# A change to a kernel

A Trainium2 kernel in raw Bass. Each change is traced through the code before it is run; then its result is given, and at the end why.

## The inputs

From the reference program:

~~~python
kernel_name = 'mk_dlrm_tower_d1_rec_r8_ef8a60'
~~~

The reference program's inputs, by name, type and shape:

~~~text
dense_ctx: float32 [2048, 16]
ids: int32 [2048, 32]
tbl_0: float32 [125000, 64]
tbl_1: float32 [12500, 64]
tbl_2: float32 [12500, 64]
tbl_3: float32 [1250, 64]
tbl_4: float32 [1250, 64]
tbl_5: float32 [125000, 64]
tbl_6: float32 [12500, 64]
tbl_7: float32 [12500, 64]
tbl_8: float32 [1000, 64]
tbl_9: float32 [125000, 64]
tbl_10: float32 [12500, 64]
tbl_11: float32 [12500, 64]
tbl_12: float32 [1000, 64]
tbl_13: float32 [1000, 64]
tbl_14: float32 [1250, 64]
tbl_15: float32 [12500, 64]
tbl_16: float32 [1000, 64]
tbl_17: float32 [12500, 64]
tbl_18: float32 [1250, 64]
tbl_19: float32 [1000, 64]
tbl_20: float32 [1000, 64]
tbl_21: float32 [1250, 64]
tbl_22: float32 [1000, 64]
tbl_23: float32 [1250, 64]
tbl_24: float32 [1000, 64]
tbl_25: float32 [1250, 64]
tbl_26: float32 [1000, 64]
tbl_27: float32 [1000, 64]
tbl_28: float32 [1000, 64]
tbl_29: float32 [1250, 64]
tbl_30: float32 [1250, 64]
tbl_31: float32 [1000, 64]
W_top1: float32 [512, 512]
b_top1: float32 [512]
W_top2: float32 [512, 256]
b_top2: float32 [256]
W_top3: float32 [256, 1]
L0_rec_kernel: float32 [64, 496, 64]
~~~

## The kernel

This version passes the check below.

~~~python
from contextlib import ExitStack
import concourse.bass as bass
from concourse import mybir
F32 = mybir.dt.float32
F32R = mybir.dt.float32r
I32 = mybir.dt.int32
ALU = mybir.AluOpType
ACT = mybir.ActivationFunctionType
B, F, E = 2048, 32, 64
DENSE, H1, H2 = 16, 512, 256
P = 128
N = 512
CHUNKS = B // N
TILES = N // P
PAIRS = F // 2
X_SLOTS = PAIRS - 1
AC_SLOT, AD_SLOT = X_SLOTS, X_SLOTS + 1
FOURS = F // 4
SLOTS = X_SLOTS + 2
def group_list():
    special = {m: [(4 * m + 1, AC_SLOT, m), (4 * m + 2, AD_SLOT, m)] for m in range(FOURS)}
    groups = [(3, 0, None)] + special[0] + [(2, 2, None), (3, 2, None), (4, 0, None), (5, 0, None)]
    for j in range(6, F):
        if j % 4 == 2:
            groups += [(j, k, None) for k in range(2)] + special[j // 4]
            groups += [(j, k, None) for k in range(2, j // 2 - 1)]
        else:
            groups += [(j, k, None) for k in range(j // 2)]
    kept = [(F - 5, k, None) for k in range(PAIRS - 3 - KEPT, PAIRS - 3)]
    groups = [g for g in groups if g not in kept]
    at = groups.index((F - 2, 0, None))
    groups.remove(special[FOURS - 1][0])
    groups[at:at] = [special[FOURS - 1][0]] + kept
    soon = [(F - 1, k, None) for k in range(3)]
    groups = [g for g in groups if g not in soon]
    at = groups.index((F - 2, EARLY_LAST, None))
    return groups[:at] + soon + groups[at:]
KEPT = 8
EARLY_LAST = 7
def slot_of(group):
    return group[1]
def field_pairs(group):
    j, s, m = group
    if m is None:
        return (2 * s, j), (2 * s + 1, j)
    return (4 * m, j), (4 * m + (2 if s == AC_SLOT else 3), j)
GROUPS = group_list()
DUOS = len(GROUPS) // 2
QUADS = len(GROUPS) // 4
DUO = [sorted(GROUPS[2 * d:2 * d + 2], key=slot_of) for d in range(DUOS)]
Z_QUADS = P // 8
Z_BANKS = -(-QUADS // Z_QUADS)
SUM_ROWS = 2 * (QUADS - (Z_BANKS - 1) * Z_QUADS)
PIECE = 1024
PIECE_GROUPS = PIECE // (2 * E)
PIECES = len(GROUPS) // PIECE_GROUPS
STAGES, LATE_STAGES = 4, 2
EARLY = PIECES - STAGES
BORROWED_SLOT = X_SLOTS - LATE_STAGES * PIECE // N
ROW_RING = 4
HALF_RING = 4
def half_slots():
    slots = {}
    for j in range(1, F):
        if j % 4 >= 2 and j < F - 2:
            slots[j] = j % 4 - 2
        elif j < 20:
            slots[j] = 3 - j % 4
        else:
            slots[j] = 2 + j % 2
    return slots
HALF_SLOT = half_slots()
def predecessor(j):
    here = [i for i in range(1, j) if HALF_SLOT[i] == HALF_SLOT[j]]
    if here:
        return here[-1], 0
    return [i for i in range(1, F) if HALF_SLOT[i] == HALF_SLOT[j]][-1], 1
def stage_of(p):
    if p < EARLY:
        return p % STAGES, p // STAGES + 1
    return STAGES + (p - EARLY) % LATE_STAGES, (p - EARLY) // LATE_STAGES + 1
def duos_where(test):
    return [d for d in range(DUOS) if any(test(g) for g in DUO[d])]
FIRST_DUO = {q: duos_where(lambda g: g[0] // 2 == q and g[2] is None)[0] for q in range(1, PAIRS)}
FIRST_DUO[0] = 0
FIRST_OF = {j: duos_where(lambda g: g[0] == j and g[1] >= 3 or g[0] == j < F - 1)[0] for j in range(1, F)}
LAST_MOVING = {j: duos_where(lambda g: g[0] == j)[-1] for j in range(1, F)}
LAST_READ = {s: duos_where(lambda g: slot_of(g) == s)[-1] for s in range(X_SLOTS)}
SPECIAL_DUO = {m: duos_where(lambda g: g[2] == m)[-1] for m in range(FOURS)}
PIECES_BY = {q: min(PIECES, -(-PIECES * (q + 1) // (BORROWED_SLOT - 1))) for q in range(PAIRS)}
def split_schedule():
    at = {}
    for q in range(2, PAIRS):
        first = FIRST_DUO[q]
        places = [predecessor(2 * q + h) for h in range(2)]
        free = max([LAST_MOVING[i] + 1 for i, last_chunk in places if not last_chunk] or [0])
        even = free + 2 + free % 2
        at[2 * q] = even if even < first else first - 1
        at[2 * q + 1] = min(at[2 * q] + 2, first)
    return at
SPLIT_BEFORE = split_schedule()
TURN_BEFORE = {q: 0 if q < 4 else max(FIRST_DUO[q - 2], SPLIT_BEFORE[2 * q - 3]) for q in range(2, PAIRS)}
TURN_BEFORE[3] = 1
NEXT_SPLIT = {LAST_MOVING[F - 2] + 2: 1, LAST_MOVING[F - 2] + 5: 2, LAST_MOVING[F - 2] + 6: 3}
NEXT_TURN = {max(FIRST_DUO[PAIRS - 2], SPLIT_BEFORE[F - 3]): 0, SPLIT_BEFORE[F - 1]: 1, LAST_MOVING[F - 2] + 3: 2}
COPY_BEFORE = {kb: DUO[2 * (Z_QUADS * (kb + 1) + 1)][-1][0] // 2 + 2 for kb in range(Z_BANKS - 1)}
def z_rows():
    rows, dense = [], 0
    for kb in range(Z_BANKS):
        for r in range(P):
            column_tile, s, half = r // 32, r % 32 // 2, r % 2
            quad = kb * Z_QUADS + s
            if quad < QUADS:
                group = DUO[2 * quad + column_tile // 2][column_tile % 2]
                rows.append(field_pairs(group)[half])
            else:
                rows.append(dense)
                dense += 1
    return rows
def dlrm_tower(nc, ids, tables, pair_kernel, dense, w1, b1, w2, b2, w3, z_dram, out):
    with ExitStack() as ctx:
        def psum(name, shape):
            return ctx.enter_context(nc.psum_tensor(name, shape, F32))
        def sem(name):
            return ctx.enter_context(nc.semaphore(name))
        place = [-(-nc.sbuf_base // 32) * 32]
        def sb(name, shape, dt, at=place):
            width = 4
            for s in shape[1:]:
                width *= s
            t = nc.alloc_sbuf_tensor_at(name, shape, dt, offset=at[0])
            at[0] += -(-width // 32) * 32
            return t
        kernel_at = place[0]
        freed = [place[0]]
        kernel_sb = sb("kernel_sb", [P, len(GROUPS), 2 * E], F32R)
        staged = [nc.alloc_sbuf_tensor_at(f"staged{i}", [P, PIECE], F32, offset=kernel_at + (EARLY + i) * 4 * PIECE)
                  for i in range(STAGES)]
        multiplier = sb("multiplier", [P, SLOTS, N], F32)
        rows = sb("rows", [P, ROW_RING, TILES, 2, E], F32)
        halves = sb("halves", [P, HALF_RING, 2, N], F32R)
        products = sb("products", [P, 4, 2, N], F32)
        sums = sb("sums", [P, N], F32)
        idx = sb("idx", [P, TILES, F], I32)
        identity = sb("identity", [P, P], F32)
        selector = sb("selector", [P, 62], F32)
        w1_sb = sb("w1_sb", [P, 4, H1], F32, freed)
        w2_sb = sb("w2_sb", [P, 4, H2], F32, freed)
        w3_sb = sb("w3_sb", [P, 2], F32, freed)
        b1_sb = sb("b1_sb", [P, 4], F32, freed)
        b2_sb = sb("b2_sb", [P, 2], F32, freed)
        z_sb = sb("z_sb", [P, CHUNKS, Z_BANKS, N], F32, freed)
        h1_sb = sb("h1_sb", [P, 2, 4, N], F32, freed)
        h2_sb = sb("h2_sb", [P, 2, 2, N], F32, freed)
        y_sb = sb("y_sb", [1, B], F32, freed)
        freed_duo = -(-(freed[0] - kernel_at) // (4 * 2 * E * 2))
        y_ps = [psum(f"y_ps{i}", [P, 2, N]) for i in range(2)]
        sum_ps = [psum(f"sum_ps{i}", [P, N]) for i in range(2)]
        turned = [psum(f"turned{i}", [P, N]) for i in range(2)]
        ids_landed = sem("ids_landed")
        rows_landed = [sem(f"rows_landed{i}") for i in range(ROW_RING)]
        pool_passed = sem("pool_passed")
        identity_cleared = sem("identity_cleared")
        identity_made = sem("identity_made")
        selector_cleared = sem("selector_cleared")
        selector_made = sem("selector_made")
        kernel_landed = [sem(f"kernel_landed{i}") for i in range(STAGES + LATE_STAGES)]
        kernel_high = sem("kernel_high")
        kernel_split = sem("kernel_split")
        pair_turned = sem("pair_turned")
        pair_stored = sem("pair_stored")
        special_stored = sem("special_stored")
        field_split = sem("field_split")
        field_ready = sem("field_ready")
        duo_ready = sem("duo_ready")
        duo_multiplied = sem("duo_multiplied")
        quad_summed = sem("quad_summed")
        bank_copied = sem("bank_copied")
        bank_spilled = sem("bank_spilled")
        dense_placed = sem("dense_placed")
        weights_landed = sem("weights_landed")
        z_landed = [sem(f"z_landed{c}") for c in range(CHUNKS)]
        h1_ready = sem("h1_ready")
        h1_kept = sem("h1_kept")
        h2_ready = sem("h2_ready")
        h2_kept = sem("h2_kept")
        y_ready = sem("y_ready")
        y_kept = sem("y_kept")
        out_written = sem("out_written")
        SPILLED = (Z_BANKS - 1 + 4) * 16
        def loaded(p, lo, hi):
            stage = stage_of(p)[0]
            if stage < STAGES:
                return staged[stage][lo:hi, :]
            at = BORROWED_SLOT + (stage - STAGES) * PIECE // N
            return multiplier[lo:hi, at:at + PIECE // N, :].rearrange("p s n -> p (s n)")
        def kept(p, lo, hi):
            return kernel_sb[lo:hi, p * PIECE_GROUPS:(p + 1) * PIECE_GROUPS, :].rearrange("p g e -> p (g e)")
        block = ctx.enter_context(nc.Block())
        @block.gpsimd
        def _(pool):
            nc.gpsimd.memset(identity[:], 0.0).then_inc(identity_cleared, 1)
            pool.wait_ge(identity_cleared, 1)
            nc.gpsimd.affine_select(out=identity[:], in_=identity[:], compare_op=ALU.not_equal, fill=1.0, base=0,
                                    pattern=[[-1, P]], channel_multiplier=1).then_inc(identity_made, 1)
            def gather(c, first):
                if not first:
                    for s in range(ROW_RING):
                        pool.wait_ge(rows_landed[s], c * (PAIRS // ROW_RING) * 2 * TILES * 16)
                        pool.sem_inc(pool_passed, 1)
                src = ids[:, 0] if first else ids[:, bass.ds(c, 1)].rearrange("p o t f -> p (o t) f")
                pool.dma_start(idx[:], src).then_inc(ids_landed, 16)
                pool.wait_ge(ids_landed, c * 16 + 16)
                pool.sem_inc(pool_passed, 1)
                for q in range(PAIRS):
                    if not first or q >= ROW_RING:
                        pool.wait_ge(pair_turned, c * PAIRS + (q - ROW_RING + 1))
                        pool.sem_inc(pool_passed, 1)
                    for h in range(2):
                        j = 2 * q + h
                        for t in range(TILES):
                            pool.indirect_dma_start(rows[:, q % ROW_RING, t, h, :], None, tables[j],
                                                    bass.IndirectOffsetOnAxis(ap=idx[:, t, j:j + 1], axis=0)
                                                    ).then_inc(rows_landed[q % ROW_RING], 16)
            gather(0, True)
            with pool.Fori(1, CHUNKS) as c:
                gather(c, False)
        @block.sync
        def _(sp):
            for p in range(PIECES):
                stage, uses = stage_of(p)
                if uses > 1:
                    sp.wait_ge(kernel_split, p + 1 - (STAGES if p < EARLY else LATE_STAGES))
                for half in range(2):
                    sp.dma_start(loaded(p, half * E, half * E + E), pair_kernel[p]).then_inc(kernel_landed[stage], 16)
            for q in range(4):
                sp.dma_start(z_dram[Z_BANKS - 1, q * 32 + SUM_ROWS:q * 32 + 32, :],
                             dense[q * 4:q * 4 + 4, :]).then_inc(dense_placed, 16)
            def spill(c, kb):
                sp.wait_ge(bank_copied, c * Z_BANKS + kb + 1)
                if kb < Z_BANKS - 1:
                    sp.dma_start(z_dram[kb, :, bass.ds(c * N, N)], sums[:]).then_inc(bank_spilled, 16)
                else:
                    for q in range(4):
                        sp.dma_start(z_dram[kb, q * 32:q * 32 + SUM_ROWS, bass.ds(c * N, N)],
                                     sums[q * 32:q * 32 + SUM_ROWS, :]).then_inc(bank_spilled, 16)
            for kb in range(Z_BANKS - 1):
                spill(0, kb)
            with sp.Fori(1, CHUNKS) as c:
                spill(c - 1, Z_BANKS - 1)
                for kb in range(Z_BANKS - 1):
                    spill(c, kb)
            sp.wait_ge(duo_ready, (CHUNKS - 1) * DUOS + freed_duo)
            for dst, src in ((w1_sb, w1), (w2_sb, w2), (w3_sb, w3), (b1_sb, b1), (b2_sb, b2)):
                sp.dma_start(dst[:], src).then_inc(weights_landed, 16)
            sp.wait_ge(dense_placed, 4 * 16)
            for c in range(CHUNKS):
                if c == CHUNKS - 1:
                    spill(c, Z_BANKS - 1)
                sp.wait_ge(bank_spilled, (c + 1) * SPILLED)
                sp.dma_start(z_sb[:, c], z_dram[:, :, c * N:c * N + N].rearrange("k p n -> p k n")).then_inc(z_landed[c], 16)
            sp.wait_ge(y_kept, CHUNKS)
            sp.dma_start(out, y_sb[:]).then_inc(out_written, 16)
            sp.wait_ge(out_written, 16)
        @block.tensor
        def _(pe):
            def turn(c, q, first):
                pe.wait_ge(rows_landed[q % ROW_RING], (c * (PAIRS // ROW_RING) + q // ROW_RING + 1) * 2 * TILES * 16)
                if q >= 2:
                    pe.wait_ge(field_split, c * (F - 1) + 2 * q - 3)
                elif not first:
                    pe.wait_ge(field_split, (c - 1) * (F - 1) + F - 3 + 2 * q)
                for t in range(TILES):
                    last = nc.tensor.transpose(turned[q % 2][:, t * P:(t + 1) * P],
                                               rows[:, q % ROW_RING, t].rearrange("p h e -> p (h e)"), identity[:])
                last.then_inc(pair_turned, 1)
            def bilinear(c, d, first):
                if not first or d >= 2:
                    pe.wait_ge(duo_multiplied, c * DUOS + d - 1)
                for bank, group in enumerate(DUO[d]):
                    for half in range(2):
                        last = nc.tensor.matmul(y_ps[d % 2][:, bank, :], kernel_sb[:, GROUPS.index(group), :],
                                                halves[:, HALF_SLOT[group[0]], half, :],
                                                start=(half == 0), stop=(half == 1))
                last.then_inc(duo_ready, 1)
            def add_up(c, quad, first):
                pe.wait_ge(duo_multiplied, c * DUOS + 2 * quad + 2)
                kb, s = quad // Z_QUADS, quad % Z_QUADS
                if s == 0 and not (first and kb < 2):
                    pe.wait_ge(bank_copied, c * Z_BANKS + kb - 1)
                for q in range(4):
                    last = nc.tensor.matmul(sum_ps[kb % 2][32 * q:32 * q + 32, :], selector[:, 30 - 2 * s:62 - 2 * s],
                                            products[:, (2 * quad + q // 2) % 4, q % 2, :],
                                            start=(s == 0), stop=(s == Z_QUADS - 1 or quad == QUADS - 1))
                last.then_inc(quad_summed, 1)
            def chunk(c, first):
                if first:
                    pe.wait_ge(identity_made, 1)
                    turn(c, 0, first)
                    turn(c, 1, first)
                pieces, fields = 0, 0
                for d in range(DUOS):
                    if d in NEXT_TURN and first:
                        turn(c + 1, NEXT_TURN[d], False)
                    elif d in NEXT_TURN:
                        with pe.If(c < CHUNKS - 1):
                            turn(c + 1, NEXT_TURN[d], False)
                    for q in range(2 if first else 3, PAIRS):
                        if TURN_BEFORE[q] == d:
                            turn(c, q, first)
                    if max(g[0] for g in DUO[d]) > fields:
                        fields = max(g[0] for g in DUO[d])
                        pe.wait_ge(field_ready, c * (F - 1) + fields)
                    if first and d * 2 // PIECE_GROUPS + 1 > pieces:
                        pieces = d * 2 // PIECE_GROUPS + 1
                        pe.wait_ge(kernel_split, pieces)
                    bilinear(c, d, first)
                    if d % 2 and d > 2:
                        add_up(c, d // 2 - 1, first)
                    elif d == 0 and not first:
                        add_up(c - 1, QUADS - 1, False)
            chunk(0, True)
            with pe.Fori(1, CHUNKS) as c:
                chunk(c, False)
            add_up(CHUNKS - 1, QUADS - 1, False)
            def layer1(c):
                pe.wait_ge(z_landed[c], 16)
                for n in range(4):
                    if c:
                        pe.wait_ge(h1_kept, (c - 1) * 4 + n + 1)
                    else:
                        pe.wait_ge(duo_multiplied, CHUNKS * DUOS)
                    for kb in range(4):
                        last = nc.tensor.matmul(y_ps[n // 2][:, n % 2, :], w1_sb[:, kb, n * P:n * P + P],
                                                z_sb[:, c, kb, :], start=(kb == 0), stop=(kb == 3))
                    last.then_inc(h1_ready, 1)
            def layer2(c):
                pe.wait_ge(h1_kept, 4 * c + 4)
                for n in range(2):
                    if c:
                        pe.wait_ge(h2_kept, (c - 1) * 2 + n + 1)
                    else:
                        pe.wait_ge(bank_copied, CHUNKS * Z_BANKS)
                    for kb in range(4):
                        last = nc.tensor.matmul(sum_ps[n][:], w2_sb[:, kb, n * P:n * P + P], h1_sb[:, c % 2, kb, :],
                                                start=(kb == 0), stop=(kb == 3))
                    last.then_inc(h2_ready, 1)
            def layer3(c):
                pe.wait_ge(h2_kept, 2 * c + 2)
                if c >= 2:
                    pe.wait_ge(y_kept, c - 1)
                for kb in range(2):
                    last = nc.tensor.matmul(turned[c % 2][0:1, :], w3_sb[:, kb:kb + 1], h2_sb[:, c % 2, kb, :],
                                            start=(kb == 0), stop=(kb == 1))
                last.then_inc(y_ready, 1)
            pe.wait_ge(weights_landed, 5 * 16)
            for step in range(CHUNKS + 2):
                if step < CHUNKS:
                    layer1(step)
                if 1 <= step <= CHUNKS:
                    layer2(step - 1)
                if step >= 2:
                    layer3(step - 2)
        @block.scalar
        def _(act):
            def kernel_piece_high(p):
                stage, uses = stage_of(p)
                act.wait_ge(kernel_landed[stage], uses * 32)
                if p >= EARLY:
                    act.wait_ge(kernel_split, EARLY)
                nc.scalar.activation(kept(p, 0, P), loaded(p, 0, P), ACT.Copy).then_inc(kernel_high, 1)
            def copy(dst, src):
                return nc.scalar.activation(dst, src, ACT.Copy)
            def half(h):
                return slice(h * E, h * E + E)
            def store(c, q, first):
                act.wait_ge(pair_turned, c * PAIRS + q + 1)
                bank = turned[q % 2]
                if q == X_SLOTS:
                    special(c, q // 2, bank, first)
                for h in range(2):
                    j = 2 * q + h
                    if j:
                        before, last_chunk = predecessor(j)
                        if not last_chunk:
                            act.wait_ge(duo_ready, c * DUOS + LAST_MOVING[before] + 1)
                        elif not first:
                            act.wait_ge(duo_ready, (c - 1) * DUOS + LAST_MOVING[before] + 1)
                        last = copy(halves[half(h), HALF_SLOT[j], 0, :], bank[half(h), :])
                if q < X_SLOTS:
                    if not first:
                        act.wait_ge(duo_multiplied, (c - 1) * DUOS + LAST_READ[q] + 1)
                    elif q == BORROWED_SLOT:
                        act.wait_ge(kernel_split, PIECES)
                    last = copy(multiplier[:, q, :], bank[:])
                last.then_inc(pair_stored, 1)
            def special(c, m, cd, first):
                if m:
                    act.wait_ge(duo_multiplied, c * DUOS + SPECIAL_DUO[m - 1] + 1)
                elif not first:
                    act.wait_ge(duo_multiplied, (c - 1) * DUOS + SPECIAL_DUO[FOURS - 1] + 1)
                copy(multiplier[half(0), AC_SLOT:AD_SLOT + 1, :],
                     multiplier[half(0), 2 * m, :].unsqueeze(1).broadcast_to([E, 2, N]))
                copy(multiplier[half(1), AC_SLOT, :], cd[half(0), :])
                copy(multiplier[half(1), AD_SLOT, :], cd[half(1), :]).then_inc(special_stored, 1)
            def twin(c, q, first):
                act.wait_ge(pair_stored, c * PAIRS + q + 1)
                fields = [(h, 2 * q + h) for h in range(2) if 2 * q + h]
                for h, j in fields:
                    copy(halves[half(1 - h), HALF_SLOT[j], 0, :], halves[half(h), HALF_SLOT[j], 0, :].bitcast(F32))
                if q % 2 and q < X_SLOTS:
                    special(c, q // 2, multiplier[:, q, :], first)
                for h, j in fields:
                    act.wait_ge(field_split, c * (F - 1) + j)
                    copy(halves[half(1 - h), HALF_SLOT[j], 1, :],
                         halves[half(h), HALF_SLOT[j], 1, :].bitcast(F32)).then_inc(field_ready, 1)
            def copy_bank(c, kb, first):
                act.wait_ge(quad_summed, c * QUADS + min(Z_QUADS * (kb + 1), QUADS))
                if not first or kb:
                    act.wait_ge(bank_spilled, c * SPILLED + kb * 16)
                nc.scalar.activation(sums[:], sum_ps[kb % 2][:], ACT.Copy).then_inc(bank_copied, 1)
            def chunk(c, first):
                for q in range(PAIRS):
                    if first:
                        for p in range(PIECES_BY[q - 1] if q else 0, PIECES_BY[q]):
                            kernel_piece_high(p)
                    for kb in range(Z_BANKS - 1):
                        if COPY_BEFORE[kb] == q:
                            copy_bank(c, kb, first)
                    store(c, q, first)
                    twin(c, q, first)
                    if q == 2 and not first:
                        copy_bank(c - 1, Z_BANKS - 1, False)
                for kb in range(Z_BANKS - 1):
                    if COPY_BEFORE[kb] >= PAIRS:
                        copy_bank(c, kb, first)
            chunk(0, True)
            with act.Fori(1, CHUNKS) as c:
                chunk(c, False)
            copy_bank(CHUNKS - 1, Z_BANKS - 1, False)
            def keep1(c):
                if c >= 2:
                    act.wait_ge(h2_ready, 2 * (c - 1))
                for n in range(4):
                    act.wait_ge(h1_ready, 4 * c + n + 1)
                    nc.scalar.activation(h1_sb[:, c % 2, n, :], y_ps[n // 2][:, n % 2, :], ACT.Relu,
                                         bias=b1_sb[:, n:n + 1]).then_inc(h1_kept, 1)
            def keep2(c):
                if c >= 2:
                    act.wait_ge(y_ready, c - 1)
                for n in range(2):
                    act.wait_ge(h2_ready, 2 * c + n + 1)
                    nc.scalar.activation(h2_sb[:, c % 2, n, :], sum_ps[n][:], ACT.Relu,
                                         bias=b2_sb[:, n:n + 1]).then_inc(h2_kept, 1)
            act.wait_ge(weights_landed, 5 * 16)
            for step in range(CHUNKS + 1):
                if step < CHUNKS:
                    keep1(step)
                if step >= 1:
                    keep2(step - 1)
        @block.vector
        def _(dve):
            nc.vector.memset(selector[:], 0.0).then_inc(selector_cleared, 1)
            dve.wait_ge(selector_cleared, 1)
            nc.vector.memset(selector[0:E, 30:31], 1.0).then_inc(selector_made, 1)
            nc.vector.memset(selector[E:P, 31:32], 1.0).then_inc(selector_made, 1)
            def kernel_piece_low(p):
                dve.wait_ge(kernel_high, p + 1)
                nc.vector.tensor_tensor(kept(p, E, P), loaded(p, E, P), kept(p, E, P).bitcast(F32),
                                        ALU.subtract).then_inc(kernel_split, 1)
            def split(c, j):
                dve.wait_ge(pair_stored, c * PAIRS + j // 2 + 1)
                at = slice(j % 2 * E, j % 2 * E + E)
                nc.vector.tensor_tensor(halves[at, HALF_SLOT[j], 1, :], turned[j // 2 % 2][at, :],
                                        halves[at, HALF_SLOT[j], 0, :].bitcast(F32), ALU.subtract).then_inc(field_split, 1)
            def multiply(c, d, first):
                if not first or d >= 4:
                    dve.wait_ge(quad_summed, c * QUADS + d // 2 - 1)
                dve.wait_ge(duo_ready, c * DUOS + d + 1)
                s0, s1 = (slot_of(g) for g in DUO[d])
                if s0 == s1:
                    for bank in range(2):
                        last = nc.vector.tensor_tensor(products[:, d % 4, bank, :], y_ps[d % 2][:, bank, :],
                                                       multiplier[:, s0, :], ALU.mult)
                else:
                    last = nc.vector.tensor_tensor(products[:, d % 4], y_ps[d % 2][:],
                                                   multiplier[:, s0:s1 + 1:s1 - s0, :], ALU.mult)
                last.then_inc(duo_multiplied, 1)
            def chunk(c, first):
                def split_next(j):
                    if first and (j % 2 == 0 or j == 1):
                        q = j // 2
                        for p in range(PIECES_BY[q - 1] if q else 0, PIECES_BY[q]):
                            kernel_piece_low(p)
                    split(c, j)
                if first:
                    for j in range(1, 4):
                        split_next(j)
                pairs, fours = 0, 0
                for d in range(DUOS):
                    if d in NEXT_SPLIT and first:
                        split(c + 1, NEXT_SPLIT[d])
                    elif d in NEXT_SPLIT:
                        with dve.If(c < CHUNKS - 1):
                            split(c + 1, NEXT_SPLIT[d])
                    for j in range(4, F):
                        if SPLIT_BEFORE[j] == d:
                            split_next(j)
                    for _, s, m in DUO[d]:
                        if m is None and s + 1 > pairs:
                            pairs = s + 1
                            dve.wait_ge(pair_stored, c * PAIRS + pairs)
                        elif m is not None and m + 1 > fours:
                            fours = m + 1
                            dve.wait_ge(special_stored, c * FOURS + fours)
                    multiply(c, d, first)
            chunk(0, True)
            with dve.Fori(1, CHUNKS) as c:
                chunk(c, False)
            for c in range(CHUNKS):
                dve.wait_ge(y_ready, c + 1)
                nc.vector.tensor_copy(y_sb[:, c * N:c * N + N], turned[c % 2][0:1, :]).then_inc(y_kept, 1)
def kernel(**inputs):
    import numpy as np
    import concourse.bacc as bacc
    from concourse.bass_utils import run_bass_kernel_spmd
    pair_number = {}
    for i in range(F):
        for j in range(i + 1, F):
            pair_number[i, j] = len(pair_number)
    ids = np.ascontiguousarray(np.asarray(inputs["ids"]).reshape(CHUNKS, TILES, P, F).transpose(2, 0, 1, 3))
    by_pair = np.asarray(inputs["L0_rec_kernel"]).transpose(1, 0, 2)
    k = np.stack([by_pair[pair_number[i, j]] if i < j else by_pair[pair_number[j, i]].T
                  for g in GROUPS for i, j in field_pairs(g)], axis=1).reshape(E, PIECES, PIECE)
    pair_kernel = np.ascontiguousarray(k.transpose(1, 0, 2))
    pairs = len(pair_number)
    w1_rows = [pair_number[min(r), max(r)] if isinstance(r, tuple) else pairs + r for r in z_rows()]
    w1 = np.ascontiguousarray(np.asarray(inputs["W_top1"])[w1_rows].reshape(4, P, H1).transpose(1, 0, 2))
    w2 = np.ascontiguousarray(np.asarray(inputs["W_top2"]).reshape(4, P, H2).transpose(1, 0, 2))
    w3 = np.ascontiguousarray(np.asarray(inputs["W_top3"]).reshape(2, P).T)
    b1 = np.ascontiguousarray(np.asarray(inputs["b_top1"]).reshape(4, P).T)
    b2 = np.ascontiguousarray(np.asarray(inputs["b_top2"]).reshape(2, P).T)
    dense = np.ascontiguousarray(np.asarray(inputs["dense_ctx"]).T)
    arrays = {"ids": ids, "pair_kernel": pair_kernel, "dense": dense, "w1": w1, "b1": b1, "w2": w2, "b2": b2, "w3": w3}
    for f in range(F):
        arrays[f"tbl_{f}"] = np.ascontiguousarray(inputs[f"tbl_{f}"])
    nc = bacc.Bacc("TRN2", target_bir_lowering=False, num_devices=1)
    ap = {n: nc.dram_tensor(n + "_dram", a.shape, mybir.dt.from_np(a.dtype), kind="ExternalInput").ap()
          for n, a in arrays.items()}
    z_dram = nc.dram_tensor("z_dram", (Z_BANKS, P, B), F32, kind="Internal").ap()
    out = nc.dram_tensor("out_dram", (1, B), F32, kind="ExternalOutput").ap()
    dlrm_tower(nc, ap["ids"], [ap[f"tbl_{f}"] for f in range(F)], ap["pair_kernel"], ap["dense"], ap["w1"], ap["b1"],
               ap["w2"], ap["b2"], ap["w3"], z_dram, out)
    r = run_bass_kernel_spmd(nc, [{n + "_dram": a for n, a in arrays.items()}], core_ids=[0])
    return r.results[0]["out_dram"].reshape(B, 1)
~~~

## The check

Each version is built for the chip and then run in the instruction-level simulator with its race detector on. The run must end, and the outputs must be finite and agree with the reference within bounds. A version can fail by a data race, a semaphore race, a deadlock, NaN or inf, wrong values, a read of memory that it has not written, or a refusal by the build. The simulator fills memory that was never written with NaN and refuses most reads of bytes that still belong to an earlier tile.

## Change 1, to the kernel above

~~~diff
--- before.py
+++ after.py
@@ -19,24 +19,27 @@
 SLOTS = X_SLOTS + 2
 def group_list():
     special = {m: [(4 * m + 1, AC_SLOT, m), (4 * m + 2, AD_SLOT, m)] for m in range(FOURS)}
-    groups = [(3, 0, None)] + special[0] + [(2, 2, None), (3, 2, None), (4, 0, None), (5, 0, None)]
-    for j in range(6, F):
+    groups = [(3, 0, None), (2, 2, None), (3, 2, None), (2, 3, None), (3, 3, None)] + special[0]
+    groups += [(4, 0, None), (5, 0, None), (4, 4, None), (5, 4, None)] + special[1]
+    groups += [(7, 2, None), (6, 0, None), (7, 0, None), (6, 4, None), (7, 4, None)]
+    groups += [(j, k, None) for k in (0, 1, 6) for j in (8, 9)]
+    for j in range(10, F):
         if j % 4 == 2:
             groups += [(j, k, None) for k in range(2)] + special[j // 4]
             groups += [(j, k, None) for k in range(2, j // 2 - 1)]
         else:
-            groups += [(j, k, None) for k in range(j // 2)]
+            groups += [(j, k, None) for k in range(j // 2) if not (j // 2 == 6 and k == 4)]
     kept = [(F - 5, k, None) for k in range(PAIRS - 3 - KEPT, PAIRS - 3)]
     groups = [g for g in groups if g not in kept]
+    groups.remove(special[FOURS - 1][0])
     at = groups.index((F - 2, 0, None))
-    groups.remove(special[FOURS - 1][0])
     groups[at:at] = [special[FOURS - 1][0]] + kept
-    soon = [(F - 1, k, None) for k in range(3)]
+    soon = [(F - 1, k, None) for k in range(4)]
     groups = [g for g in groups if g not in soon]
     at = groups.index((F - 2, EARLY_LAST, None))
     return groups[:at] + soon + groups[at:]
 KEPT = 8
-EARLY_LAST = 7
+EARLY_LAST = 5
 def slot_of(group):
     return group[1]
 def field_pairs(group):
@@ -81,28 +84,41 @@
     return STAGES + (p - EARLY) % LATE_STAGES, (p - EARLY) // LATE_STAGES + 1
 def duos_where(test):
     return [d for d in range(DUOS) if any(test(g) for g in DUO[d])]
-FIRST_DUO = {q: duos_where(lambda g: g[0] // 2 == q and g[2] is None)[0] for q in range(1, PAIRS)}
-FIRST_DUO[0] = 0
-FIRST_OF = {j: duos_where(lambda g: g[0] == j and g[1] >= 3 or g[0] == j < F - 1)[0] for j in range(1, F)}
+FIRST_MOVING = {j: duos_where(lambda g: g[0] == j)[0] for j in range(1, F)}
 LAST_MOVING = {j: duos_where(lambda g: g[0] == j)[-1] for j in range(1, F)}
 LAST_READ = {s: duos_where(lambda g: slot_of(g) == s)[-1] for s in range(X_SLOTS)}
 SPECIAL_DUO = {m: duos_where(lambda g: g[2] == m)[-1] for m in range(FOURS)}
-PIECES_BY = {q: min(PIECES, -(-PIECES * (q + 1) // (BORROWED_SLOT - 1))) for q in range(PAIRS)}
+STEPS = [(2, 3), (1,)] + [(2 * q, 2 * q + 1) for q in range(2, PAIRS)]
+RANK = {j: r + 1 for r, j in enumerate(j for step in STEPS for j in step)}
+FIRST_USE = {q: duos_where(lambda g: g[0] // 2 == q or g[1] == q)[0] for q in range(PAIRS)}
+FIRST_DUO = {q: min(FIRST_MOVING[2 * q], FIRST_MOVING[2 * q + 1]) for q in range(2, PAIRS)}
+FIRST_DUO[PAIRS - 1] = FIRST_MOVING[F - 2]
 def split_schedule():
     at = {}
     for q in range(2, PAIRS):
+        free = max([0] + [LAST_MOVING[i] + 1 for i, last_chunk in map(predecessor, (2 * q, 2 * q + 1))
+                          if not last_chunk])
+        even = free + 1 + (free + 1) % 2
         first = FIRST_DUO[q]
-        places = [predecessor(2 * q + h) for h in range(2)]
-        free = max([LAST_MOVING[i] + 1 for i, last_chunk in places if not last_chunk] or [0])
-        even = free + 2 + free % 2
-        at[2 * q] = even if even < first else first - 1
-        at[2 * q + 1] = min(at[2 * q] + 2, first)
+        at[2 * q] = even if even < first else max(min(free, first), min(even, first - 1))
+        at[2 * q + 1] = max(at[2 * q], min(at[2 * q] + 2, FIRST_MOVING[2 * q + 1] - 1))
     return at
 SPLIT_BEFORE = split_schedule()
-TURN_BEFORE = {q: 0 if q < 4 else max(FIRST_DUO[q - 2], SPLIT_BEFORE[2 * q - 3]) for q in range(2, PAIRS)}
-TURN_BEFORE[3] = 1
-NEXT_SPLIT = {LAST_MOVING[F - 2] + 2: 1, LAST_MOVING[F - 2] + 5: 2, LAST_MOVING[F - 2] + 6: 3}
-NEXT_TURN = {max(FIRST_DUO[PAIRS - 2], SPLIT_BEFORE[F - 3]): 0, SPLIT_BEFORE[F - 1]: 1, LAST_MOVING[F - 2] + 3: 2}
+TURN_BEFORE = {q: FIRST_DUO[q - 3] if q > 5 else q - 4 for q in range(4, PAIRS)}
+FIRST_TURN = {q: max(FIRST_USE[q - 1], FIRST_USE[q] - 3) for q in range(4, PAIRS)}
+NEXT_TURN = {FIRST_DUO[PAIRS - 2]: 0, SPLIT_BEFORE[F - 1] + 1: 1, LAST_READ[0] + 3: 2, LAST_READ[0] + 4: 3}
+NEXT_SPLIT = {LAST_READ[0] + 4: 2, LAST_READ[0] + 6: 3, DUOS - 1: 1}
+LAST_PIECES = BORROWED_SLOT - 2
+PIECES_BY = {q: min(PIECES, -(-PIECES * q // LAST_PIECES)) for q in range(2, PAIRS)}
+def piece_schedule():
+    at = {}
+    for q in range(3, PAIRS):
+        start, end = SPLIT_BEFORE[2 * q - 1] + 1, SPLIT_BEFORE[2 * q + 1] + 1
+        pieces = range(PIECES_BY[q - 1], PIECES_BY[q])
+        for n, p in enumerate(pieces):
+            at[p] = start + n * (end - start) // len(pieces)
+    return at
+PIECE_BEFORE = piece_schedule()
 COPY_BEFORE = {kb: DUO[2 * (Z_QUADS * (kb + 1) + 1)][-1][0] // 2 + 2 for kb in range(Z_BANKS - 1)}
 def z_rows():
     rows, dense = [], 0
@@ -170,6 +186,7 @@
         pair_turned = sem("pair_turned")
         pair_stored = sem("pair_stored")
         special_stored = sem("special_stored")
+        field_high = sem("field_high")
         field_split = sem("field_split")
         field_ready = sem("field_ready")
         duo_ready = sem("duo_ready")
@@ -266,10 +283,10 @@
         def _(pe):
             def turn(c, q, first):
                 pe.wait_ge(rows_landed[q % ROW_RING], (c * (PAIRS // ROW_RING) + q // ROW_RING + 1) * 2 * TILES * 16)
-                if q >= 2:
-                    pe.wait_ge(field_split, c * (F - 1) + 2 * q - 3)
-                elif not first:
-                    pe.wait_ge(field_split, (c - 1) * (F - 1) + F - 3 + 2 * q)
+                if q == 1 and not first:
+                    pe.wait_ge(field_split, c * (F - 1))
+                elif q >= 2 or not first:
+                    pe.wait_ge(pair_stored, c * X_SLOTS + max(q - 1, 0))
                 for t in range(TILES):
                     last = nc.tensor.transpose(turned[q % 2][:, t * P:(t + 1) * P],
                                                rows[:, q % ROW_RING, t].rearrange("p h e -> p (h e)"), identity[:])
@@ -296,8 +313,8 @@
             def chunk(c, first):
                 if first:
                     pe.wait_ge(identity_made, 1)
-                    turn(c, 0, first)
-                    turn(c, 1, first)
+                    for q in range(4):
+                        turn(c, q, first)
                 pieces, fields = 0, 0
                 for d in range(DUOS):
                     if d in NEXT_TURN and first:
@@ -305,11 +322,11 @@
                     elif d in NEXT_TURN:
                         with pe.If(c < CHUNKS - 1):
                             turn(c + 1, NEXT_TURN[d], False)
-                    for q in range(2 if first else 3, PAIRS):
-                        if TURN_BEFORE[q] == d:
+                    for q, before in (FIRST_TURN if first else TURN_BEFORE).items():
+                        if before == d:
                             turn(c, q, first)
-                    if max(g[0] for g in DUO[d]) > fields:
-                        fields = max(g[0] for g in DUO[d])
+                    if max(RANK[g[0]] for g in DUO[d]) > fields:
+                        fields = max(RANK[g[0]] for g in DUO[d])
                         pe.wait_ge(field_ready, c * (F - 1) + fields)
                     if first and d * 2 // PIECE_GROUPS + 1 > pieces:
                         pieces = d * 2 // PIECE_GROUPS + 1
@@ -375,60 +392,77 @@
                 return slice(h * E, h * E + E)
             def store(c, q, first):
                 act.wait_ge(pair_turned, c * PAIRS + q + 1)
-                bank = turned[q % 2]
-                if q == X_SLOTS:
-                    special(c, q // 2, bank, first)
-                for h in range(2):
-                    j = 2 * q + h
-                    if j:
-                        before, last_chunk = predecessor(j)
-                        if not last_chunk:
-                            act.wait_ge(duo_ready, c * DUOS + LAST_MOVING[before] + 1)
-                        elif not first:
-                            act.wait_ge(duo_ready, (c - 1) * DUOS + LAST_MOVING[before] + 1)
-                        last = copy(halves[half(h), HALF_SLOT[j], 0, :], bank[half(h), :])
-                if q < X_SLOTS:
-                    if not first:
-                        act.wait_ge(duo_multiplied, (c - 1) * DUOS + LAST_READ[q] + 1)
-                    elif q == BORROWED_SLOT:
-                        act.wait_ge(kernel_split, PIECES)
-                    last = copy(multiplier[:, q, :], bank[:])
-                last.then_inc(pair_stored, 1)
-            def special(c, m, cd, first):
+                if not first:
+                    act.wait_ge(duo_multiplied, (c - 1) * DUOS + LAST_READ[q] + 1)
+                elif q == BORROWED_SLOT:
+                    act.wait_ge(kernel_split, PIECES)
+                copy(multiplier[:, q, :], turned[q % 2][:]).then_inc(pair_stored, 1)
+            def special(c, m, first):
                 if m:
                     act.wait_ge(duo_multiplied, c * DUOS + SPECIAL_DUO[m - 1] + 1)
                 elif not first:
                     act.wait_ge(duo_multiplied, (c - 1) * DUOS + SPECIAL_DUO[FOURS - 1] + 1)
+                if m == FOURS - 1:
+                    act.wait_ge(pair_turned, c * PAIRS + PAIRS)
+                    cd = turned[1]
+                else:
+                    act.wait_ge(pair_stored, c * X_SLOTS + 2 * m + 2)
+                    cd = multiplier[:, 2 * m + 1, :]
                 copy(multiplier[half(0), AC_SLOT:AD_SLOT + 1, :],
                      multiplier[half(0), 2 * m, :].unsqueeze(1).broadcast_to([E, 2, N]))
                 copy(multiplier[half(1), AC_SLOT, :], cd[half(0), :])
                 copy(multiplier[half(1), AD_SLOT, :], cd[half(1), :]).then_inc(special_stored, 1)
-            def twin(c, q, first):
-                act.wait_ge(pair_stored, c * PAIRS + q + 1)
-                fields = [(h, 2 * q + h) for h in range(2) if 2 * q + h]
-                for h, j in fields:
-                    copy(halves[half(1 - h), HALF_SLOT[j], 0, :], halves[half(h), HALF_SLOT[j], 0, :].bitcast(F32))
-                if q % 2 and q < X_SLOTS:
-                    special(c, q // 2, multiplier[:, q, :], first)
-                for h, j in fields:
-                    act.wait_ge(field_split, c * (F - 1) + j)
-                    copy(halves[half(1 - h), HALF_SLOT[j], 1, :],
-                         halves[half(h), HALF_SLOT[j], 1, :].bitcast(F32)).then_inc(field_ready, 1)
+            def prepare(c, fields, first):
+                own = {j: half(j % 2) for j in fields}
+                other = {j: half(1 - j % 2) for j in fields}
+                for j in fields:
+                    before, last_chunk = predecessor(j)
+                    if not last_chunk:
+                        act.wait_ge(duo_ready, c * DUOS + LAST_MOVING[before] + 1)
+                    elif not first:
+                        act.wait_ge(duo_ready, (c - 1) * DUOS + LAST_MOVING[before] + 1)
+                    if j // 2 == X_SLOTS:
+                        source = turned[1][own[j], :]
+                    else:
+                        act.wait_ge(pair_stored, c * X_SLOTS + j // 2 + 1)
+                        source = multiplier[own[j], j // 2, :]
+                    copy(halves[own[j], HALF_SLOT[j], 0, :], source).then_inc(field_high, 1)
+                for j in fields:
+                    act.wait_ge(field_high, c * (F - 1) + RANK[j])
+                    copy(halves[other[j], HALF_SLOT[j], 0, :], halves[own[j], HALF_SLOT[j], 0, :].bitcast(F32))
+                    act.wait_ge(field_split, c * (F - 1) + RANK[j])
+                    copy(halves[other[j], HALF_SLOT[j], 1, :],
+                         halves[own[j], HALF_SLOT[j], 1, :].bitcast(F32)).then_inc(field_ready, 1)
             def copy_bank(c, kb, first):
                 act.wait_ge(quad_summed, c * QUADS + min(Z_QUADS * (kb + 1), QUADS))
                 if not first or kb:
                     act.wait_ge(bank_spilled, c * SPILLED + kb * 16)
                 nc.scalar.activation(sums[:], sum_ps[kb % 2][:], ACT.Copy).then_inc(bank_copied, 1)
             def chunk(c, first):
-                for q in range(PAIRS):
-                    if first:
-                        for p in range(PIECES_BY[q - 1] if q else 0, PIECES_BY[q]):
+                if first:
+                    for p in range(PIECES_BY[2]):
+                        kernel_piece_high(p)
+                store(c, 0, first)
+                store(c, 1, first)
+                prepare(c, (2, 3), first)
+                store(c, 2, first)
+                store(c, 3, first)
+                prepare(c, (1,), first)
+                special(c, 0, first)
+                for q in range(2, PAIRS):
+                    if first and q > 2:
+                        for p in range(PIECES_BY[q - 1], PIECES_BY[q]):
                             kernel_piece_high(p)
                     for kb in range(Z_BANKS - 1):
                         if COPY_BEFORE[kb] == q:
                             copy_bank(c, kb, first)
-                    store(c, q, first)
-                    twin(c, q, first)
+                    if not first and q + 2 < X_SLOTS:
+                        store(c, q + 2, first)
+                    prepare(c, (2 * q, 2 * q + 1), first)
+                    if first and 3 < q + 1 < X_SLOTS:
+                        store(c, q + 1, first)
+                    if q % 2 == 0:
+                        special(c, q // 2, first)
                     if q == 2 and not first:
                         copy_bank(c - 1, Z_BANKS - 1, False)
                 for kb in range(Z_BANKS - 1):
@@ -469,10 +503,11 @@
                 nc.vector.tensor_tensor(kept(p, E, P), loaded(p, E, P), kept(p, E, P).bitcast(F32),
                                         ALU.subtract).then_inc(kernel_split, 1)
             def split(c, j):
-                dve.wait_ge(pair_stored, c * PAIRS + j // 2 + 1)
+                dve.wait_ge(field_high, c * (F - 1) + RANK[j])
                 at = slice(j % 2 * E, j % 2 * E + E)
-                nc.vector.tensor_tensor(halves[at, HALF_SLOT[j], 1, :], turned[j // 2 % 2][at, :],
-                                        halves[at, HALF_SLOT[j], 0, :].bitcast(F32), ALU.subtract).then_inc(field_split, 1)
+                x = turned[1][at, :] if j // 2 == X_SLOTS else multiplier[at, j // 2, :]
+                nc.vector.tensor_tensor(halves[at, HALF_SLOT[j], 1, :], x, halves[at, HALF_SLOT[j], 0, :].bitcast(F32),
+                                        ALU.subtract).then_inc(field_split, 1)
             def multiply(c, d, first):
                 if not first or d >= 4:
                     dve.wait_ge(quad_summed, c * QUADS + d // 2 - 1)
@@ -487,15 +522,11 @@
                                                    multiplier[:, s0:s1 + 1:s1 - s0, :], ALU.mult)
                 last.then_inc(duo_multiplied, 1)
             def chunk(c, first):
-                def split_next(j):
-                    if first and (j % 2 == 0 or j == 1):
-                        q = j // 2
-                        for p in range(PIECES_BY[q - 1] if q else 0, PIECES_BY[q]):
-                            kernel_piece_low(p)
-                    split(c, j)
                 if first:
-                    for j in range(1, 4):
-                        split_next(j)
+                    for p in range(PIECES_BY[2]):
+                        kernel_piece_low(p)
+                    for j in (2, 3, 1):
+                        split(c, j)
                 pairs, fours = 0, 0
                 for d in range(DUOS):
                     if d in NEXT_SPLIT and first:
@@ -505,11 +536,14 @@
                             split(c + 1, NEXT_SPLIT[d])
                     for j in range(4, F):
                         if SPLIT_BEFORE[j] == d:
-                            split_next(j)
+                            split(c, j)
+                    for p in range(PIECES_BY[2], PIECES):
+                        if first and PIECE_BEFORE[p] == d:
+                            kernel_piece_low(p)
                     for _, s, m in DUO[d]:
                         if m is None and s + 1 > pairs:
                             pairs = s + 1
-                            dve.wait_ge(pair_stored, c * PAIRS + pairs)
+                            dve.wait_ge(pair_stored, c * X_SLOTS + pairs)
                         elif m is not None and m + 1 > fours:
                             fours = m + 1
                             dve.wait_ge(special_stored, c * FOURS + fours)
~~~

### Trace

1. Hunks in order.
 - `group_list`: new order for fields 2 to 9; group (12|13, 4) is dropped; `EARLY_LAST` becomes 5; `soon` holds 4 groups.
 - Schedules: `RANK`, `FIRST_USE`, `FIRST_MOVING`, `SPLIT_BEFORE`, `TURN_BEFORE`/`FIRST_TURN`, `NEXT_*`, `PIECES_BY` and `PIECE_BEFORE` are new or rewritten.
 - Semaphore `field_high` is added.
 - PE: `turn` waits on `pair_stored` in units of `X_SLOTS`, four turns come up front, and field waits go by `RANK`.
 - ACT: `store` writes only `multiplier`; `prepare` fills `halves`; `special` takes its own waits; the chunk order changes.
 - DVE: `split` reads `multiplier`; pieces are placed by `PIECE_BEFORE`; pair waits count in `X_SLOTS`.

2. Do the new groups still cover every field pair once? (2,3),(3,3) give 6-2, 7-2, 6-3, 7-3, replacing (6,1),(7,1). (4,4),(5,4) replace (8,2),(9,2). (6,4),(7,4) replace (8,3),(9,3). (8,6),(9,6) give 12-8, 13-8, 12-9, 13-9, replacing (12,4),(13,4), which `not (j // 2 == 6 and k == 4)` drops. The count stays 248: 124 duos, 62 quads, 31 pieces. The host arrays are built from `GROUPS`, so they follow it.

3. The first indices are 0 (3,0); 1 (2,2); 2 (3,2); 3 (2,3); 4 (3,3); 5 (1,AC); 6 (2,AD); 7 (4,0); 8 (5,0); 9 (4,4); 10 (5,4); 11 (5,AC); 12 (6,AD); 13 (7,2); 14 (6,0). `kept` and `soon` concern fields 27 and 31, so nothing shifts here. Duo 3 is (4,0) with (2,AD), duo 4 is (5,0) with (4,4), and duo 6 is (6,AD) with (7,2).

4. `pair_stored` count: the first chunk stores q = 0..3, then `if first and 3 < q + 1 < X_SLOTS` stores 4..14. Later chunks store q + 2 = 4..14. Both make 15, matching `c * X_SLOTS`.

5. `turned` banks: is `turn` safe with the split wait removed? Turn q needs store q-2, and `max(q - 1, 0)` is that count. Turn 1 of the next chunk overwrites pair 15, read by `special(7)`, the high copies and splits 30 and 31. `special(7)` is issued at q = 14, ahead of `prepare(30, 31)`. The ScalarE queue is strict FIFO, split waits on `field_high`, and the turn waits for `field_split` at c*31. The splits of 30 and 31 rank last, so the bank is free.

6. `multiplier` is now a split source. `prepare` waits for `field_split` before its last copies, so ACT has seen each split before it re-stores that slot a chunk later. Both split inputs start on the same partition, 0 or 64.

7. `RANK`: 2→1, 3→2, 1→3, 4→4, 5→5, 6→6, 7→7. DVE opens with splits (2, 3, 1), the ACT order.

8. Split positions, by hand.
 - Field 4: its predecessor is in the last chunk; field 5 follows field 1, whose last duo is 2. `free` = 3, `even` = 4, `first` = 3, so `at[4]` = max(min(3,3), min(4,2)) = 3 and `at[5]` = max(3, min(5, 3)) = 3.
 - Fields 6 and 7: the predecessors are 2 (duos 0, 1, 3) and 3 (last duo 2). `free` = 4, `even` = 4+1+1 = 6, `FIRST_DUO[3]` = 6. 6 < 6 is false, so `at[6]` = max(min(4,6), min(6,5)) = 5, and `at[7]` = max(5, min(7,5)) = 5.
 DVE performs splits 6 and 7 only on reaching d = 5.

9. Pieces: `LAST_PIECES` = 9, `PIECES_BY[2]` = 7, `PIECES_BY[3]` = 11. `PIECE_BEFORE` for 7..10 is 4, 4, 5, 5. ACT's high copies of 7..10 need loads gated by `kernel_split` up to 7, which the opening seven pieces supply. ACT passes them.

10. First-chunk ACT order: pieces 0..6, store 0, store 1, prepare (2,3), store 2, store 3, prepare (1,), special 0. At q = 2 come prepare (4,5) and special(1). Does q = 2 store another pair? The guard is 3 < 3, false. `pair_stored` stands at 4. prepare (4,5) needs `duo_ready` 3 and the splits made at d = 3. special(1) waits for `duo_multiplied` ≥ `SPECIAL_DUO[0]` + 1 = 4, so duos 0 to 3, which read slots 0, 2, 3 and AC/AD only. It passes.

11. At q = 3: high pieces 7..10, then `prepare(c, (6, 7), first)`, then store(4), since 3 < 4. Inside prepare, high copies 6 and 7 pass on `duo_ready` 4 and 3 and `pair_stored` 4. The twin loop then has `act.wait_ge(field_split, c * (F - 1) + RANK[j])`, that is `field_split` ≥ 6. Splits 2, 3, 1, 4 and 5 make 5.

12. DVE at d = 4 in the first chunk: no split is due, and pieces 7 and 8 are done. Group (4,4) then has s + 1 = 5 > pairs = 4, so `dve.wait_ge(pair_stored, c * X_SLOTS + pairs)` wants 5. The fifth increment is store(4), which ACT issues only after prepare (6,7). ACT wants the sixth `field_split`, which DVE issues only at d = 5.

13. Can another increment break the ring? `pair_stored` is raised only in `store` on ACT, and `field_split` only in `split` on DVE. Both queues run in program order. PE's `FIRST_TURN[4]` = max(1, 4-3) = 1 supplies turn 4 early, but ACT never reaches the store that would read it. Later chunks do store(4) at q = 2, ahead of prepare (4,5), so only chunk 0 has this ring, and it comes first.

14. Could a race come earlier, in duos 0 to 3? Turn 2 waits for store 0 and turn 3 for store 1. Split waits on `field_high`. Half slot 2 is refilled by field 5 after `duo_ready` 3. Borrowed slots 11 to 14 are untouched so far. Nothing unordered appears there.

15. Forecast: the certain fault is a circular wait in the first chunk. DVE at duo 4 waits for `pair_stored` 5 while ACT in prepare (6,7) waits for `field_split` 6. It holds on every schedule, so the run should stop in deadlock.

Verdict before the run: it deadlocks (chance of passing: 3 in 100).

### Result

The version deadlocked.

~~~text
DeadlockException: Deadlock detected!
simulate(): machine quiescent with 12 timeline(s) still parked — deadlock:
  Core 0: ACT waits for DVE, DVE waits for ACT.
  The program has branches, so an instruction said to be still to come may never run.
  Core 0: ACT is stuck at I-3997 (Activation, kernel.py:390): field_split (Sem122) is 5 and must be >= 6. DVE I-4935 (TensorTensor, kernel.py:509) would add 1, but comes 2 instructions after I-4932, where DVE is stuck; 59 more instructions would add to it.
  Core 0: DVE is stuck at I-4932 (EventSemaphore, just before kernel.py:521): pair_stored (Sem119) is 4 and must be >= 5. ACT I-4003 (Activation, kernel.py:390) would add 1, but comes 3 instructions after I-3997, where ACT is stuck; 25 more instructions would add to it.
  Core 0: PE is stuck at I-1230 (EventSemaphore, just befor
~~~

## Trying a fix

Steps 11 and 12 found it: ACT lacks `field_split` 6, DVE `pair_stored` 5. `store(q + 1)` must precede `prepare`. Duo 11 (slot 6) repeats the ring; `FIRST_TURN[8]` = 27 lies beyond piece 25's wait at duo 23; `FIRST_TURN[15]` ties with `NEXT_TURN` at 90.

~~~diff
--- before.py
+++ after.py
@@ -106,5 +106,5 @@
 SPLIT_BEFORE = split_schedule()
 TURN_BEFORE = {q: FIRST_DUO[q - 3] if q > 5 else q - 4 for q in range(4, PAIRS)}
-FIRST_TURN = {q: max(FIRST_USE[q - 1], FIRST_USE[q] - 3) for q in range(4, PAIRS)}
+FIRST_TURN = {q: FIRST_DUO[q - 2] for q in range(4, PAIRS)}
 NEXT_TURN = {FIRST_DUO[PAIRS - 2]: 0, SPLIT_BEFORE[F - 1] + 1: 1, LAST_READ[0] + 3: 2, LAST_READ[0] + 4: 3}
 NEXT_SPLIT = {LAST_READ[0] + 4: 2, LAST_READ[0] + 6: 3, DUOS - 1: 1}
@@ -459,7 +459,7 @@
                     if not first and q + 2 < X_SLOTS:
                         store(c, q + 2, first)
-                    prepare(c, (2 * q, 2 * q + 1), first)
                     if first and 3 < q + 1 < X_SLOTS:
                         store(c, q + 1, first)
+                    prepare(c, (2 * q, 2 * q + 1), first)
                     if q % 2 == 0:
                         special(c, q // 2, first)
~~~

Stores 4 and 6 now precede the copies that wait for splits at duos 5 and 12. The new turns, at duos 3, 6, 9, 12, 17 up to 81, need only fields and pieces already prepared. Moving the stores alone would make PE's late turns wait on those copies, so both edits are needed. Store 11 needs piece 30, at duo 33, before split 20 at 42. A fault in later chunks is the remaining risk. Chance of passing: 85 in 100.

The patched version passed the check.

The run confirms that the cycle is gone and that all chunks end with values within bounds, though not on a chip. The patch cures it, but "must precede" holds for stores 4 and 6 alone; splits 6 and 7 before duo 4 would also break the first ring. Chunk 0's prepares at q = 4 and q = 6 to 13 now follow a store needlessly. The turns also need earlier stores and gathered rows, not "only fields and pieces". The sentence on moving the stores alone has the wait backwards: PE's turn 7, at duo 19, already stood behind its wait at duo 17 for the copies of field 12. The move would set those copies behind store 7, which needs turn 7, and so close a ring; earlier turns open it. Neither edit was run alone.

## Why change 1 failed

The code gives the rule: two in-order engines stop when each one's wait counts an increment that the other issues after its own wait. Before the change, apart from (2, 2), (3, 2) and the AC and AD groups, a field's groups read only slots of lower pairs, already stored, and `store` preceded the same pair's split waits in `twin`. Store 2 came behind the waits for splits 1 to 3 alone, which DVE issued ahead of duo 0. A chip would hang too, because the semaphore waits are part of the program.

The trace in hindsight. Step 13 decided it, joining the waits found in steps 11 and 12, and the numbers behind steps 8 and 9 hold when recounted. The trace stopped at the first ring: it followed neither slot 6 nor the late turns, which the try found by reading. Those later faults were never run. The failing run settles the first ring alone; the pass of the patched version settles the later chunks for that version, not for the failing one.

To carry over. When a change makes a slot be read earlier or its store come later, check in the first chunk and in the later ones that the store filling it is issued ahead of any wait on a split that the reader issues only after that read.
